# A change to a kernel

A Trainium2 kernel in raw Bass. Each change is traced through the code before it is run; then its result is given, and at the end why.

## The kernel

This version passes the check below. Parts that the changes do not touch are left out, as marked.

~~~python
import concourse.bass as bass
from concourse import mybir
from contextlib import ExitStack
def gnn_program(nc, A, out):
    fp32 = mybir.dt.float32
    i32 = mybir.dt.int32
    ALU = mybir.AluOpType
    ACT = mybir.ActivationFunctionType
    AX = mybir.AxisListType
    P = 128
    N = out.shape[0]
    ED = A["edge_attr_64"].shape[0]
    K = A["src"].shape[2]
    CH = A["src"].shape[0]
    TILES = K * CH
    PAIRS = CH // 2
    GR = -(-K // 2)
    NP = A["x_cols"].shape[1]
    Q = 4
    BLK = Q * P
    NS = NP // BLK
    H, F = 8, 16
    FW = F + 1
    MW = H * FW
    SW = MW + H
    RW = SW + H
    JH = H * K
    S1 = K + 1
    NB = N // 64 + 1
    NBLK = -(-N // P)
    QN = [min(Q, NBLK - Q * s) for s in range(NS)]
    BATCH = [(0, 4), (4, 8), (8, 12), (12, K)]
    HALF = 8
    BIG = float(2 ** 100)
    SLOPE = 0.2
    EPS_LN = 1e-5
    PIECES = 4
    PIECE = TILES // PIECES
    JOIN = 2 * H * S1 + 2 * JH
    ctx = ExitStack()
    with ctx:
        def sb(name, shape, dt=fp32):
            return ctx.enter_context(nc.sbuf_tensor(name, shape, dt))
        counters = []
        def sem(name, counter=False):
            s = ctx.enter_context(nc.semaphore(name))
            if counter:
                counters.append(s)
            return s
        def chunk_sem(name):
            return sem(name, counter=True)
        def dram(name, shape, dt=fp32):
            return nc.dram_tensor(name, shape, dt, kind="Internal").ap()
# ... lines 54 to 60 left out
        G = sb("G", [P, 2, K, SW])
# ... lines 62 to 67 left out
        EF = HALF * P
        shared = sb("shared", [P, NB * P + 2 * EF])
        btab = shared[:, 0:NB * P].rearrange("p (j f) -> p j f", j=NB)
        ef = shared[:, NB * P:NB * P + 2 * EF].rearrange("p (b n) -> p b n", b=2)
        taken = [0]
        def part(n):
            o = taken[0]
            taken[0] += n
            return shared[:, o:o + n]
# ... lines 77 to 96 left out
        s_hid = part(2 * BLK).rearrange("p (r n) -> p r n", r=2)
        assert taken[0] <= NB * P + 2 * EF
        taken[0] = some_at
        NH = NBLK * H
# ... lines 101 to 103 left out
        own_rows = part(3 * Q * MW).rearrange("p (r q n) -> p r q n", r=3, q=Q)
        assert taken[0] <= NB * P + 2 * EF
        scratch = msg[:, :, :, :].rearrange("p b k n -> p (b k n)")
        gflat = G[:, :, :, :].rearrange("p b k n -> p (b k n)")
        mflat = memb[:, :, :].rearrange("p b n -> p (b n)")
        tflat = membT[:, :, :].rearrange("p k n -> p (k n)")
        def ring(flat, at, count, width=BLK):
            return flat[:, at:at + count * width].rearrange("p (r n) -> p r n", r=count)
        s_r, s_y, s_t = (ring(gflat, 2 * k * BLK, 2) for k in range(3))
        tab = ring(scratch, 0, 2, Q * RW).rearrange("p r (q n) -> p r q n", q=Q)
        s_new = ring(scratch, 2 * Q * RW, 3)
        s_x, s_base = ring(mflat, 0, 3), ring(mflat, 3 * BLK, 2)
        s_xb = ring(tflat, 0, 3)
        assert 2 * Q * RW + 3 * BLK <= 2 * K * SW and 5 * BLK <= 2 * K * P and 3 * BLK <= K * P
        def rowsof(a):
            return a.rearrange("p (q f) -> p q f", f=P)
        stats = sb("stats", [P, Q, 6])
        mv = sb("mv", [P, 2, 2, Q, 2])
        varn = sb("varn", [P, 2, 2, Q])
        rstd = sb("rstd", [P, 2, 2, Q])
        shift = sb("shift", [P, 2, 2, Q])
        minus_half = sb("minus_half", [P, Q])
        bnst = sb("bnst", [P, NS, 6])
        bnmv = sb("bnmv", [P, 2])
        bnsc = sb("bnsc", [P, 3])
        ident = sb("ident", [P, P])
        ones = sb("ones", [P, P])
        iota = sb("iota", [P, P])
        head8 = sb("head8", [P, H])
        head4 = sb("head4", [P, H])
        w1e = sb("w1e", [P, P])
        w2u = sb("w2u", [P, P])
        u1 = sb("u1", [P, 2, P])
        u2 = sb("u2", [P, P])
        wsk = sb("wsk", [P, P])
        wext = sb("wext", [P, 3, RW])
        atts = sb("atts", [P, 6, H])
        reps = sb("reps", [P, 6, P])
        biasrep = sb("biasrep", [P, 3, RW])
        b2_u1 = sb("b2_u1", [1, P])
        COL = {n: k for k, n in enumerate(
            ["L0_gnn_c1", "L0_gnn_b2", "L3_gnn_bias", "L3_gnn_gamma", "L3_gnn_beta", "L1_gnn_att_src",
             "L1_gnn_att_dst", "L2_gnn_attn_l", "L2_gnn_attn_r", "L3_gnn_att_src", "L3_gnn_att_dst",
             "L2_gnn_b_src", "L2_gnn_b_dst"])}
        REP = ["L0_gnn_gamma", "L1_gnn_ln_g", "L0_gnn_c2", "L1_gnn_gat_bias", "L0_gnn_beta", "L1_gnn_ln_b"]
        cols = sb("cols", [P, len(COL)])
        def col(name):
            return cols[:, COL[name]:COL[name] + 1]
        acc_flat = acc[:, :, :].rearrange("p w n -> p (w n)")
        TE = K * P + 1
        t_int = acc_flat[0:CH, 0:TE].bitcast(i32)
        t_flt = acc_flat[0:CH, TE:2 * TE]
        t_marks = acc_flat[0:CH, 2 * TE:2 * TE + 3 * K * P].rearrange("p (m n) -> p m n", m=3)
        TO = 2 * TE + 3 * K * P
        t_dst = acc_flat[:, TO:TO + TILES].bitcast(i32)
        TJ = TO + TILES
        t_join = acc_flat[0:CH, TJ:TJ + JOIN]
        t_small = acc_flat[0:CH, TJ + JOIN:TJ + JOIN + 8 * S1].rearrange("p (m k) -> p m k", m=8)
        TW = TJ + JOIN + 8 * S1
        t_skip = acc_flat[:, TW:TW + P]
        SO = 4 * BLK
# ... lines 165 to 171 left out
        ps = ctx.enter_context(nc.psum_tensor("ps", [P, 8, BLK], fp32))
# ... lines 173 to 189 left out
        gather_paced = sem("gather_paced")
        built = sem("constants_built")
        cleared = sem("weights_cleared")
        spread_in = sem("spread_weights_loaded")
# ... lines 194 to 227 left out
        fac_out, fac_spread, fac_used = (chunk_sem(f"factor_{w}") for w in ("turned", "spread", "applied"))
        max_first, max_ready, softened = chunk_sem("maxima_with_carry"), chunk_sem("maxima_ready"), chunk_sem("scores_softened")
        diff_ready, wgt_ready, wgt_turned = chunk_sem("differences_ready"), chunk_sem("weights_ready"), chunk_sem("weights_turned")
        maxf_ready, maxf_turned, maxf_kept = (chunk_sem(f"first_maxima_{w}") for w in ("ready", "turned", "kept"))
        row_clear = sem("run_slots_cleared")
        x_in = [sem(f"n_rows_loaded{r}") for r in range(3)]
        own_in = [sem(f"n_own_rows_loaded{r}") for r in range(3)]
        xnew_stored = [sem(f"n_new_rows_stored{r}") for r in range(3)]
        stored = [sem(f"n_table_rows_stored{r}") for r in range(2)]
        n_counts, n_some_out, n_some_in, n_some_row = (sem(f"n0_{w}") for w in (
            "counts", "flags_turned", "flags_kept", "flags_in_a_row"))
        n_agg, n_aggT_out, n_aggT_in, n_hid_out, n_hid_in = (sem(f"n0_{w}") for w in (
            "means", "means_turned", "means_kept", "hidden_out", "hidden"))
        n_dm, n_w, n_sel = (sem(f"n1_{w}") for w in ("differences", "weights", "shares"))
        n_upd, n_base, n_xb, n_read = (sem(f"n_{w}") for w in ("update_out", "base_ready", "residual_ready", "rows_read"))
        n_var, n_rstd, n_shift = ([sem(f"n_{w}{k}") for k in range(2)] for w in ("variance", "deviation", "shift"))
        n_y, n_xnew, n_newT, n_kept = (sem(f"n_{w}") for w in ("inner_ready", "new_rows", "turned", "turned_kept"))
        n_tab_out, n_tab_in, n_adt = (sem(f"n_{w}") for w in ("table_out", "table_ready", "target_scores_kept"))
        nvec, pvec = sem("node_vector_step"), sem("node_pool_step")
        b_feat, b_in = sem("b_feature"), sem("b_kept")
        bn_var, bn_rstd, bn_ready = sem("batch_variance"), sem("batch_deviation"), sem("batch_statistics")
        f_relu, f_res = sem("f_relu"), sem("f_residual")
        block = ctx.enter_context(nc.Block())
        N_LOADS = 13 + len(COL) + len(REP)
        N_BUILT = 10
        XP = [0, 3, 6, 9, NS]
        STEP_TABLES, STEP_ATT = 11, 12
        INNER, OUTER = 2 * NS, 3 * NS
        SLOTS = range(-3, NS + 4)
        PART = 4
        def at(t, late):
            return t - late if 0 <= t - late < NS else None
        def cols_of(s):
            return slice(s * BLK, s * BLK + QN[s] * P)
        def even(s, a, b):
            return acc[:, 8 * s + 1:8 * s + 2 * QN[s]:2, a:b]
        def odd_low(s, a, b):
            return acc[0:64, 8 * s:8 * s + 2 * QN[s] - 1:2, a:b]
        def odd_high(s, a, b):
            return acc[64:P, 8 * s + 2:8 * s + 2 * QN[s] + 1:2, a:b]
        PARTS = [(0, PART * Q), (PART * Q, NBLK)]
        def shares(m, s):
            return sel[:, m, s * Q * H:(s * Q + QN[s]) * H].rearrange("p (q h) -> p q h", h=H)
        def ring_uses(g, count):
            return g // count
        def past(l, c):
            return 2 + CH * l + c
        def gpast(l, c):
            return 2 + CH * (l - 1) + c
        @block.sync
        def _(sp):
            n_in = [0]
            def load(dst, src, s=loaded):
                sp.dma_start(dst, src).then_inc(s, 16)
                n_in[0] += s is loaded
            for k in range(4):
                d = slice(XP[k] * BLK, XP[k + 1] * BLK)
                load(xT[:, d], A["x_cols"][:, d], x_loaded[k])
                if k == 0:
                    for h in range(2):
                        load(w1[:, h, :], A["L0_gnn_W1"][h * P:(h + 1) * P, :], first_loaded)
                    load(b1rep, A["L0_gnn_b1"].rearrange("(o n) -> o n", o=1).to_broadcast([P, P]), first_loaded)
                    load(t_dst, A["dst_cols"], first_loaded)
            load(t_int, A["dst_rows"])
            for counter in counters:
                sp.sem_inc(counter, 1)
            def load_indices(l, c, b):
                sp.dma_start(idx[:, b, :], A["src"][bass.ds(c, 1), :, :]
                             .rearrange("o p k -> p (o k)")).then_inc(idx_loaded[b], 16)
            def load_edge_features(c, b):
                t0 = c * (K * P)
                sp.dma_start(ef[0:ED, b, :], A["edge_attr_64"][:, bass.ds(t0, EF)]).then_inc(ef_loaded[b], 16)
                sp.dma_start(ef[ED:2 * ED, b, 0:K * P - EF],
                             A["edge_attr_64"][:, bass.ds(t0 + EF, K * P - EF)]).then_inc(ef_loaded[b], 16)
            for b in range(2):
                load_indices(0, b, b)
                load_edge_features(b, b)
            for h in range(2):
                load(w1e[h * ED:(h + 1) * ED, :], A["L0_gnn_W1"][2 * P:2 * P + ED, :])
            load(w2t, A["L0_gnn_W2T"])
            for h in range(2):
                load(u1[:, h, :], A["L0_gnn_U1"][h * P:(h + 1) * P, :])
            load(u2[:, :], A["L0_gnn_U2"])
            load(wsk[:, :], A["L1_gnn_skip_W"])
            for k, name in enumerate(("L1_gnn_WT", "L2_gnn_W_srcT", "L2_gnn_W_dstT", "L3_gnn_WT")):
                load(wT[:, k, :], A[name])
            for name, k in COL.items():
                load(cols[:, k:k + 1], A[name].rearrange("(p o) -> p o", o=1))
            for k, name in enumerate(REP):
                load(reps[:, k, :], A[name].rearrange("(o n) -> o n", o=1).to_broadcast([P, P]))
            load(t_skip, A["L1_gnn_skip_b"].rearrange("(o n) -> o n", o=1).to_broadcast([P, P]))
            assert n_in[0] == N_LOADS, n_in
            sp.wait_ge(cleared, 1)
            for k, name in enumerate(("L1_gnn_W", "L2_gnn_W_val", "L3_gnn_W")):
                load(wext[:, k, 0:MW].rearrange("p (h f) -> p h f", h=H)[:, :, 0:F],
                     A[name].rearrange("p (h f) -> p h f", h=H), spread_in)
            load(t_bias[:, 1, 0:MW].rearrange("p (h f) -> p h f", h=H)[:, :, 0:F],
                 A["L2_gnn_b_val"].rearrange("(o h f) -> o h f", o=1, h=H), spread_in)
            def store_first(s):
                sp.wait_ge(row0_ready, s + 1)
                sp.dma_start(rows[0][s * BLK:(s + 1) * BLK, :].rearrange("(q p) c -> p q c", p=P),
                             rowsof(scratch[:, (s % 4) * BLK:(s % 4 + 1) * BLK])).then_inc(row0_stored[s % 4], 16)
            for s in range(NS):
                store_first(s)
            sp.wait_ge(step, STEP_TABLES)
            for m in range(3):
                sp.dma_start(marks_all.rearrange("(c k) (m n) -> m c k n", k=K, m=3)[m],
                             t_marks[:, m, :].rearrange("c (k n) -> c k n", k=K)).then_inc(tables_in, 16)
            sp.dma_start(joins_all, t_join).then_inc(tables_in, 16)
            def load_marks(l, c, b):
                sp.dma_start(marks[0:JH, b, :], marks_all[bass.ds(c * K, K), :].unsqueeze(0)
                             .to_broadcast([H, K, 3 * P])).then_inc(marks_loaded[b], 16)
                sp.dma_start(join[0:1, b, :], joins_all[bass.ds(c, 1), :]).then_inc(marks_loaded[b], 16)
            def edges(l, c, b, h, last=False):
                if last:
                    return
                sp.wait_ge(gathered[l][b], 16 * K * (h + 1))
                load_indices(l, c + 2, b)
                if l == 0:
                    sp.wait_ge(pre_ready[3], past(0, c))
                    load_edge_features(c + 2, b)
                else:
                    sp.wait_ge(max_ready, gpast(l, c))
                    sp.wait_ge(maxf_ready, gpast(l, c))
# ... lines 352 to 368 left out
            def store_features(l, s):
                g = NS * l + s
                n, r = QN[s], g % 3
                sp.wait_ge(n_xnew, g + 1)
                sp.dma_start(xrows[l + 1][s * BLK:s * BLK + n * P, :].rearrange("(q p) c -> p q c", p=P),
                             rowsof(s_new[:, r, 0:n * P])).then_inc(xnew_stored[r], 16)
            def store_table(l, s):
                g = NS * l + s
                n, r = QN[s], g % 2
                sp.wait_ge(n_tab_in, g + 1)
                sp.dma_start(rows[l + 1][s * BLK:s * BLK + n * P, :].rearrange("(q p) c -> p q c", p=P),
                             tab[:, r, 0:n, 0:SW]).then_inc(stored[r], 16)
# ... lines 381 to 431 left out
        def _(pool):
            nc.gpsimd.memset(ones[:, :], 1.0).then_inc(built, 1)
            nc.gpsimd.iota(iota[:, :], [[1, P]], base=0, channel_multiplier=0,
                           allow_small_or_imprecise_dtypes=True).then_inc(built, 1)
            nc.gpsimd.memset(wext[:, :, :], 0.0)
            nc.gpsimd.memset(t_bias, 0.0).then_inc(built, 1)
            pool.wait_ge(built, 3)
            nc.gpsimd.memset(t_bias[:, :, 0:MW].rearrange("p l (h f) -> p l h f", h=H)[:, :, :, F], 1.0).then_inc(built, 1)
            pool.wait_ge(built, 4)
            pool.sem_inc(cleared, 1)
            nc.gpsimd.affine_select(out=ident[:, :], in_=ones[:, :], compare_op=ALU.is_equal, fill=0.0, base=0,
                                    pattern=[[-1, P]], channel_multiplier=1).then_inc(built, 1)
            nc.gpsimd.affine_select(out=head8[:, :], in_=ones[:, 0:H], compare_op=ALU.is_ge, fill=0.0,
                                    base=0, pattern=[[-F, H]], channel_multiplier=1).then_inc(built, 1)
            pool.wait_ge(built, 6)
            nc.gpsimd.affine_select(out=head8[:, :], in_=head8[:, :], compare_op=ALU.is_ge, fill=0.0,
                                    base=F - 1, pattern=[[F, H]], channel_multiplier=-1).then_inc(built, 1)
            nc.gpsimd.affine_select(out=head4[:, :].rearrange("p (a b) -> p a b", b=2), in_=ones[:, 0:H]
                                    .rearrange("p (a b) -> p a b", b=2), compare_op=ALU.is_ge, fill=0.0,
                                    base=0, pattern=[[-2 * F, H // 2], [0, 2]], channel_multiplier=1).then_inc(built, 1)
            pool.wait_ge(built, 8)
            nc.gpsimd.affine_select(out=head4[:, :].rearrange("p (a b) -> p a b", b=2), in_=head4[:, :]
                                    .rearrange("p (a b) -> p a b", b=2), compare_op=ALU.is_ge, fill=0.0,
                                    base=2 * F - 1, pattern=[[2 * F, H // 2], [0, 2]],
                                    channel_multiplier=-1).then_inc(built, 1)
            nc.gpsimd.memset(minus_half[:, :], -0.5).then_inc(built, 1)
            def edges(l, c, b, h, early=False):
                pool.wait_ge(idx_loaded[b], 16 * (PAIRS * l + h + 1))
                if not early:
                    pool.wait_ge(messages, past(l, c - 2))
                pool.sem_inc(gather_paced, 1)
                for t in range(K):
                    nc.gpsimd.indirect_dma_start(
                        G[:, b, t, 0:rows[l].shape[1]], None, rows[l],
                        bass.IndirectOffsetOnAxis(idx[:, b, t:t + 1], 0)).then_inc(gathered[l][b], 16)
            paced = [0]
            def then(ins):
                paced[0] += 1
                ins.then_inc(pvec, 1)
                pool.wait_ge(pvec, paced[0])
            def addends(l, s):
# ... lines 473 to 476 left out
                def rep(k):
                    return reps[:, k, :].unsqueeze(1).to_broadcast([P, n, P])
# ... lines 479 to 483 left out
                else:
                    pool.wait_ge(own_in[x], 16 * (len([k for k in range(NS, g) if k % 3 == x]) + 1))
                    pool.wait_ge(n_sel, 1 if s < PART else 2)
                    then(nc.gpsimd.tensor_tensor(
                        s_base[:, g % 2, 0:n * P].rearrange("p (q h f) -> p q h f", q=n, h=H),
# ... lines 489 to 494 left out
            def power(k, l, s):
                g = NS * l + s
                pool.wait_ge(n_var[k], g + 1)
                if s >= 2:
                    pool.wait_ge((n_y, n_xnew)[k], g - 1)
                n = QN[s]
                nc.gpsimd.tensor_tensor(rstd[:, k, g % 2, 0:n], varn[:, k, g % 2, 0:n], minus_half[:, 0:n],
                                        ALU.pow).then_inc(n_rstd[k], 1)
            def node_stage(l):
                for t in SLOTS:
                    if l < 2:
                        s = at(t, 0)
                        if s is not None:
                            power(0, l, s)
                        s = at(t, -1)
                        if s is not None:
                            addends(l, s)
                    s = at(t, 0)
                    if s is not None:
                        power(1, l, s)
# ... lines 515 to 540 left out
        def _(pe):
# ... lines 542 to 552 left out
            for j in range(NBLK + 1):
                k = j // 4
                if j % 4 == 0 and k >= 2:
                    pe.wait_ge(btab_ready, k - 1)
                last = mm(ps[:, 6 + k % 2, (j % 4) * P:(j % 4 + 1) * P], xT[:, P * j:P * (j + 1)], w1[:, 1, :],
                          start=True, stop=True)
                if j % 4 == 3 or j == NBLK:
                    last.then_inc(btab_out, 1)
            def late_setup():
                pe.wait_ge(loaded, 16 * N_LOADS)
                pe.wait_ge(spread_in, 64)
                pe.wait_ge(step, STEP_ATT)
                for k, w in enumerate((0, 0, 1, 2, 3, 3)):
                    mm(ps[:, 7, k * H:(k + 1) * H], wT[:, w, :], atts[:, k, :], start=True, stop=True)
                mm(ps[0:1, 7, 48:56], col("L2_gnn_b_src"), atts[:, 2, :], start=True, stop=True)
                mm(ps[0:1, 7, 56:64], col("L2_gnn_b_dst"), atts[:, 3, :], start=True, stop=True)
                mm(ps[0:1, 7, 64:192], col("L0_gnn_b2"), u1[:, 1, :], start=True, stop=True)
                mm(ps[:, 7, 192:320], w2t, u1[:, 1, :], start=True, stop=True).then_inc(setup_pe, 1)
                pe.wait_ge(setup_copied, 1)
                mm(ps[:, 7, 0:3 * RW], ones[0:1, :], t_bias.rearrange("p l n -> p (l n)"),
                   start=True, stop=True).then_inc(setup_pe, 1)
                pe.wait_ge(setup_copied, 2)
            def turn(l, c, b, batches):
                if 0 in batches:
                    pe.wait_ge(memb_ready, past(l, c))
                for j in batches:
                    if j < 2:
                        pe.wait_ge(turned_kept[j + 2], past(l, c - 1))
                    else:
                        pe.wait_ge(turned_kept[j - 2], past(l, c))
                    for k in range(*BATCH[j]):
# ... lines 584 to 586 left out
                    last.then_inc(turned[j], 1)
            def sums(l, c, b, width, parts):
                if c is not None:
                    pe.wait_ge(added[GR - 1], past(l, c - 1))
                for k in range(K):
                    if l == 0 and k in (0, 4, 8, 12):
                        pe.wait_ge(hidden[k // 4], past(0, c))
                    last = mm(ps_sum[k // 2][:, 0:width], memb[:, b, k * P:(k + 1) * P],
                              msg[:, b, k, 0:width], start=k % 2 == 0, stop=k % 2 == 1 or k == K - 1)
                last.then_inc(summed, 1)
            def window_numbers(c):
                return nc.values_load_multi_w_load_instructions(
                    jtab[0:1, bass.ds(c * GR, GR)], engines=(pe.engine,), min_val=0, max_val=NB - 1,
                    skip_runtime_bounds_check_because="targets are node numbers")[1]
            def pre(c, b, j, win):
                pe.wait_ge(turned_kept[j], past(0, c))
                if j < 2:
                    pe.wait_ge(pre_added[j + 2], past(0, c - 1))
                else:
                    pe.wait_ge(pre_added[j - 2], past(0, c))
                for k in range(*BATCH[j]):
                    o = ps_pre[j % 2][:, (k - BATCH[j][0]) * P:(k - BATCH[j][0] + 1) * P]
                    mm(o, membT[:, k, :], btab[:, bass.ds(win[k // 2], 1), :].rearrange("p o f -> p (o f)"),
                       start=True, stop=False)
                    low = k < HALF
                    e = ef[0:ED, b, k * P:(k + 1) * P] if low else ef[ED:2 * ED, b, (k - HALF) * P:(k - HALF + 1) * P]
                    w = w1e[0:ED, :] if low else w1e[ED:2 * ED, :]
                    last = mm(o, e, w, start=False, stop=True)
                last.then_inc(pre_ready[j], 1)
            def mlp(c, b, h, ahead=True):
                win = window_numbers(c)
                pe.wait_ge(ef_loaded[b], 32 * (h + 1))
                pre(c, b, 0, win)
                pre(c, b, 1, win)
                if ahead:
                    turn(0, c + 1, 1 - b, (0, 1))
                pre(c, b, 2, win)
                if ahead:
                    turn(0, c + 1, 1 - b, (2,))
                pre(c, b, 3, win)
                if ahead:
                    turn(0, c + 1, 1 - b, (3,))
                sums(0, c, b, P + 1, None)
            def target_scores(l, c, b, k0, k1):
                if k0 == 0:
                    pe.wait_ge(adz_ready, gpast(l, c))
                for j in range(4):
                    if k0 <= BATCH[j][0] < k1:
                        pe.wait_ge(turned_kept[j], past(l, c))
                for k in range(k0, k1):
                    last = mm(ps_sc[b][0:JH, :], adz[:, k // 2, K - 1 - k:K - 1 - k + JH], membT[:, k, :],
                              start=k == 0, stop=False)
                if k1 == K:
                    last.then_inc(dst_done, 1)
            def attention(l, c, b, ahead=True):
                pe.wait_ge(sc_kept, gpast(l, c))
                mm(ps_sc[b][0:JH, :], sflat[:, :], ident[:, :], start=False, stop=True).then_inc(sc_ready, 1)
                if ahead:
                    turn(l, c + 1, 1 - b, (0, 1))
                pe.wait_ge(seg_all, gpast(l, c))
                for w, e, s in ((0, P - 1, 1), (1, 0, 0)):
                    last = mm(ps_run[:, w * H * S1:(w + 1) * H * S1].rearrange("p (h k) -> p h k", h=H)[:, :, s:s + K],
                              segm[0:JH, e:e + 1], ident[0:JH, 0:JH].rearrange("p (h k) -> p h k", h=H),
                              start=True, stop=True)
# ... lines 651 to 655 left out
                for w in range(2):
                    last = mm(ps_col[0:JH, w:w + 1], carry[0:1, w * JH:(w + 1) * JH], ones[0:1, 0:1],
                              start=True, stop=True)
                last.then_inc(carry_out, 1)
# ... lines 660 to 669 left out
                pe.wait_ge(fac_less, gpast(l, c))
                mm(ps_fac, memb[0:1, b, 0:P], factor[0:1, 2 * H:4 * H], start=True, stop=True).then_inc(fac_out, 1)
                pe.wait_ge(messages, past(l, c))
                if l == 1:
                    pe.wait_ge(maxf_kept, gpast(l, c))
                sums(l, c, b, SW if l == 1 else MW, None)
            def edges(l, c, b, h, ahead=True):
                if l == 0:
                    mlp(c, b, h, ahead)
                else:
                    attention(l, c, b, ahead)
            def turn_means(s):
                pe.wait_ge(n_agg, s + 1)
                if s:
                    pe.wait_ge(n_aggT_in, s)
                for q in range(QN[s]):
                    last = nc.tensor.transpose(n_aggT[:, q * P:(q + 1) * P], acc[:, 2 * (Q * s + q) + 1, 0:P], ident[:, :])
                last.then_inc(n_aggT_out, 1)
            def hidden_products(s):
                d = cols_of(s)
                n = QN[s] * P
                if s:
                    pe.wait_ge(n_hid_in, s)
                mm(n_hidden[:, 0:n], u1[:, 0, :], xT[:, d], start=True, stop=False)
                if s == 0:
                    pe.wait_ge(n_some_row, 32)
                mm(n_hidden[:, 0:n], b2_u1[0:1, :], some_row[0:1, d], start=False, stop=False)
                pe.wait_ge(n_aggT_in, s + 1)
                mm(n_hidden[:, 0:n], w2u[:, :], s_agg[:, s % 2, 0:n], start=False, stop=True).then_inc(n_hid_out, 1)
            def update(l, s):
                g = NS * l + s
# ... lines 701 to 712 left out
            def turn_rows(l, s):
                g = NS * l + s
                pe.wait_ge(n_xnew, g + 1)
                if s:
                    pe.wait_ge(n_kept, g)
                for q in range(QN[s]):
                    f = slice(q * P, (q + 1) * P)
                    last = nc.tensor.transpose(n_turned[:, f], s_new[:, g % 3, f], ident[:, :])
                last.then_inc(n_newT, 1)
            def table_products(l, s):
                g = NS * l + s
                pe.wait_ge(n_kept, g + 1)
                if s:
                    pe.wait_ge(n_tab_in, g)
                for q in range(QN[s]):
                    n = s * BLK + q * P
                    last = mm(n_tab[q // 2][:, (q % 2) * RW:(q % 2 + 1) * RW], xT[:, n:n + P], wext[:, l, :],
                              start=True, stop=True)
                last.then_inc(n_tab_out, 1)
# ... lines 732 to 784 left out
        def _(act):
            def copy(dst, src):
                return nc.scalar.activation(dst, src, ACT.Copy)
# ... lines 788 to 796 left out
            def keep_turned(l, c, j):
                act.wait_ge(turned[j], past(l, c))
                if l == 0:
                    act.wait_ge(pre_ready[j], past(l, c - 1))
                k0, k1 = BATCH[j]
                copy(membT[:, k0:k1, :], ps_mT[j % 2][:, 0:(k1 - k0) * P].rearrange("p (k n) -> p k n", k=k1 - k0)
                     ).then_inc(turned_kept[j], 1)
            def window_numbers(c):
                return nc.values_load_multi_w_load_instructions(
                    jtab[0:1, bass.ds(c * GR, GR)], engines=(act.engine,), min_val=0, max_val=NB - 1,
                    skip_runtime_bounds_check_because="targets are node numbers")[1]
            def pad_scores(l, c):
                win = window_numbers(c)
                act.wait_ge(dst_done, gpast(l, c - 1))
                for g in range(GR):
                    last = copy(adz[:, g, K - 1:K - 1 + JH].rearrange("p (h k) -> p h k", k=K)[:, :, 0],
                                adt[:, bass.ds(win[g] + 1, 1), :].rearrange("p o h -> p (o h)"))
                last.then_inc(adz_ready, 1)
            def relu(c, b, j):
                act.wait_ge(pre_added[j], past(0, c))
                m = msg[:, b, BATCH[j][0]:BATCH[j][1], 0:P]
                nc.scalar.activation(m, m, ACT.Relu).then_inc(hidden[j], 1)
            def mlp(c, b, ahead=True):
                for j in range(4):
                    relu(c, b, j)
                    if ahead and j == 1:
                        keep_turned(0, c + 1, 0)
                        keep_turned(0, c + 1, 1)
                    if ahead and j > 1:
                        keep_turned(0, c + 1, j)
# ... lines 827 to 849 left out
            def edges(l, c, b, h, ahead=True):
                if l == 0:
                    mlp(c, b, ahead)
                else:
                    attention(l, c, b, h, ahead)
            def normalise(dst, src, k, r, n, signal):
                for q in range(n):
                    f = slice(q * P, (q + 1) * P)
                    last = nc.scalar.activation(dst[:, f], src[:, f], ACT.Identity, bias=shift[:, k, r, q:q + 1],
                                                scale=rstd[:, k, r, q:q + 1])
                last.then_inc(signal, 1)
            def keep_means(s):
                act.wait_ge(n_aggT_out, s + 1)
                if s >= 2:
                    act.wait_ge(n_hid_out, s - 1)
                n = QN[s] * P
                copy(s_agg[:, s % 2, 0:n], n_aggT[:, 0:n]).then_inc(n_aggT_in, 1)
            def keep_hidden(s):
                act.wait_ge(n_hid_out, s + 1)
                if s >= 2:
                    act.wait_ge(n_upd, s - 1)
                n = QN[s] * P
                nc.scalar.activation(s_hid[:, s % 2, 0:n], n_hidden[:, 0:n], ACT.Relu,
                                     bias=col("L0_gnn_c1")).then_inc(n_hid_in, 1)
            def inner(l, s):
                g = NS * l + s
                act.wait_ge(n_shift[0], g + 1)
                if s >= 2:
                    act.wait_ge(n_var[1], g - 1)
                normalise(s_y[:, g % 2, :], s_r[:, g % 2, :], 0, g % 2, QN[s], n_y)
            def outer(l, s):
                g = NS * l + s
                act.wait_ge(n_shift[1], g + 1)
                if s >= 3:
                    act.wait_ge(n_newT, g - 2)
                if g >= 3 and l < 2:
                    act.wait_ge(xnew_stored[g % 3], 16 * ring_uses(g, 3))
                normalise(s_new[:, g % 3, :], s_t[:, g % 2, :], 1, g % 2, QN[s], n_xnew)
            def keep_rows(l, s):
                g = NS * l + s
                act.wait_ge(n_newT, g + 1)
                copy(xT[:, cols_of(s)], n_turned[:, 0:QN[s] * P]).then_inc(n_kept, 1)
            def keep_scores(l, s):
                g = NS * l + s
                n = QN[s]
                act.wait_ge(n_tab_in, g + 1)
                ad = tab[:, g % 2, 0:n, SW:RW]
                if l == 0:
                    copy(own_src[:, s * Q:s * Q + n, :], tab[:, g % 2, 0:n, MW:SW])
                copy(adt[:, 8 * s + 1:8 * s + 2 * n:2, :], ad)
                copy(adt[0:64, 8 * s:8 * s + 2 * n - 1:2, :], ad[0:64])
                copy(adt[64:P, 8 * s + 2:8 * s + 2 * n + 1:2, :], ad[64:P]).then_inc(n_adt, 1)
            def own_weights(part):
                j0, j1 = PARTS[part]
                act.wait_ge(n_dm, part + 1)
                e = sel[:, :, j0 * H:j1 * H]
                nc.scalar.activation(e, e, ACT.Exp).then_inc(n_w, 1)
# ... lines 907 to 933 left out
            for l in range(4):
# ... lines 935 to 944 left out
                with act.Fori(0, PAIRS - 1) as i:
                    edges(l, 2 * i + 1, 1, i)
                    edges(l, 2 * i + 2, 0, i + 1)
                edges(l, CH - 1, 1, PAIRS - 1, ahead=False)
            for s in range(NS):
                act.wait_ge(n_newT, OUTER + s + 1)
# ... lines 951 to 954 left out
            def batch_normalise(s):
                if s >= 2:
                    act.wait_ge(f_res, s - 1)
                n = QN[s] * P
                nc.scalar.activation(s_y[:, s % 2, 0:n], acc_flat[:, s * BLK:s * BLK + n], ACT.Relu, bias=bnsc[:, 1:2],
                                     scale=bnsc[:, 0:1]).then_inc(f_relu, 1)
            def last_rows(s):
                g = INNER + s
                act.wait_ge(n_shift[0], g + 1)
                if s >= 3:
                    act.wait_ge(xnew_stored[g % 3], 16 * ring_uses(g, 3))
                normalise(s_new[:, g % 3, :], ps[:, s % 2, :], 0, s % 2, QN[s], n_xnew)
            for t in SLOTS:
                s = at(t, -2)
                if s is not None:
                    batch_normalise(s)
                s = at(t, 1)
                if s is not None:
                    last_rows(s)
        @block.vector
        def _(dve):
            tt, ts, stt = nc.vector.tensor_tensor, nc.vector.tensor_scalar, nc.vector.scalar_tensor_tensor
            scan = nc.vector.tensor_tensor_scan
            done = [0]
            def link(ins):
                done[0] += 1
                ins.then_inc(step, 1)
                dve.wait_ge(step, done[0])
            dve.wait_ge(first_loaded, 16 * 4)
            link(ts(jtab[0:1, :].rearrange("p (c g) -> p c g", c=CH),
                    t_dst[0:1, :].rearrange("p (c k) -> p c k", c=CH)[:, :, 0:K:2], 6, None, ALU.arith_shift_right))
            link(ts(t_dst, t_dst, P - 1, None, ALU.bitwise_and))
            link(nc.vector.tensor_copy(rel[:, :], t_dst))
            def first_rows(s):
                dve.wait_ge(row0_out, s + 1)
                if s >= 4:
                    dve.wait_ge(row0_stored[s % 4], 16 * (s // 4))
                tt(rowsof(scratch[:, (s % 4) * BLK:(s % 4 + 1) * BLK]), rowsof(ps[:, s % 2, :]),
                   b1rep.unsqueeze(1).to_broadcast([P, Q, P]), ALU.add).then_inc(row0_ready, 1)
            for s in range(NS):
                first_rows(s)
            def make_membership(l, c, b):
                r = rel[:, bass.ds(c * K, K)].unsqueeze(2).to_broadcast([P, K, P])
                w = ps_iota.unsqueeze(1).to_broadcast([P, K, P])
                dve.wait_ge(summed, past(l, c - 2))
                tt(memb[:, b, :].rearrange("p (k n) -> p k n", k=K), r, w,
                   ALU.is_equal).then_inc(memb_ready, 1)
            def late_setup():
                dve.wait_ge(built, N_BUILT)
                for k, (m, name) in enumerate(((head4, "L1_gnn_att_src"), (head4, "L1_gnn_att_dst"), (head4, "L2_gnn_attn_l"),
                                               (head4, "L2_gnn_attn_r"), (head8, "L3_gnn_att_src"), (head8, "L3_gnn_att_dst"))):
                    o = ts(atts[:, k, :], m[:, :], col(name), None, ALU.mult)
                link(tt(reps[:, 3, :], reps[:, 3, :], t_skip, ALU.add))
            def tables():
                link(nc.vector.tensor_copy(t_flt, t_int))
                by_tile = t_flt[:, 1:TE].rearrange("p (k n) -> p k n", k=K)
                m3 = t_marks[:, :, :]
# ... lines 1012 to 1014 left out
                tt(m3[:, 2, :].rearrange("p (k n) -> p k n", k=K), by_tile, by_tile[:, :, P - 1:P].to_broadcast([CH, K, P]),
                   ALU.not_equal)
                link(nc.vector.memset(m3[:, 0, 0:1], 1.0))
                link(ts(m3, m3, -BIG, None, ALU.mult))
                first, last = by_tile[:, :, 0], by_tile[:, :, P - 1]
                before = t_flt[:, 0:1]
                cont, single, both, back = (t_small[:, m, 0:K] for m in (2, 3, 4, 5))
                nxt = t_small[:, 6, 0:K]
                tt(cont[:, 0:1], first[:, 0:1], before, ALU.is_equal)
                nc.vector.memset(nxt, 0.0)
                tt(single, first, last, ALU.is_equal)
                link(tt(cont[:, 1:K], first[:, 1:K], last[:, 0:K - 1], ALU.is_equal))
                link(nc.vector.tensor_copy(nxt[:, 0:K - 1], cont[:, 1:K]))
                tt(both, single, cont, ALU.mult)
                link(tt(back, single, nxt, ALU.mult))
                link(nc.vector.memset(t_join, -BIG))
                fwd = t_join[:, 0:H * S1].rearrange("p (h k) -> p h k", h=H)
                bwd = t_join[:, H * S1:2 * H * S1].rearrange("p (h k) -> p h k", h=H)
                c_in = t_join[:, 2 * H * S1:2 * H * S1 + JH].rearrange("p (h k) -> p h k", h=H)
                c_back = t_join[:, 2 * H * S1 + JH:JOIN].rearrange("p (h k) -> p h k", h=H)
                for k, (dst, src) in enumerate(((fwd[:, :, 1:S1], both), (bwd[:, :, 0:K], back), (c_in, cont), (c_back, nxt))):
                    o = ts(dst, src.unsqueeze(1).to_broadcast([CH, H, K]), 1.0, BIG, ALU.subtract, ALU.mult)
                link(o)
                assert done[0] == STEP_TABLES, done
            def extend_weights():
                dve.wait_ge(setup_pe, 1)
                nc.vector.tensor_copy(wext[:, :, MW:RW], ps[:, 7, 0:6 * H].rearrange("p (l n) -> p l n", l=3))
                nc.vector.tensor_copy(t_bias[:, 1, MW:RW], ps[0:1, 7, 48:64])
                nc.vector.tensor_copy(b2_u1[0:1, :], ps[0:1, 7, 64:192])
                nc.vector.tensor_copy(w2u[:, :], ps[:, 7, 192:320]).then_inc(setup_copied, 1)
                dve.wait_ge(setup_pe, 2)
                nc.vector.tensor_copy(biasrep[:, :, :].rearrange("p l n -> p (l n)"), ps[:, 7, 0:3 * RW]).then_inc(setup_copied, 1)
            def window_numbers(c):
                return nc.values_load_multi_w_load_instructions(
                    jtab[0:1, bass.ds(c * GR, GR)], engines=(dve.engine,), min_val=0, max_val=NB - 1,
                    skip_runtime_bounds_check_because="targets are node numbers")[1]
            def keep_factor(l, c):
                dve.wait_ge(fac_out, gpast(l, c))
                ts(fspread[:, :], ps_fac, 1.0, None, ALU.add).then_inc(fac_spread, 1)
            def rescale(l, c, win):
                dve.wait_ge(fac_spread, gpast(l, c))
                two = acc[:, bass.ds(win[0], 2), :]
                dve.wait_ge(added[GR - 1], past(l, c - 1))
                if l == 1:
                    tt(two[:, :, MW:SW], two[:, :, MW:SW], fspread[:, H:2 * H].unsqueeze(1).to_broadcast([P, 2, H]), ALU.mult)
                a = two[:, :, 0:MW].rearrange("p w (h c) -> p w h c", h=H)
                tt(a, a, fspread[:, 0:H].unsqueeze(1).unsqueeze(3).to_broadcast([P, 2, H, FW]), ALU.mult).then_inc(fac_used, 1)
            def add_sums(l, c, win, g0, g1):
                width = (P + 1, SW, MW, MW)[l]
                for g in range(g0, g1):
                    if g == 0 and l:
                        dve.wait_ge(fac_used, gpast(l, c))
                    else:
                        dve.wait_ge(added[g - 1], past(l, c) if g else past(l, c - 1))
                    a = acc[:, bass.ds(win[g] + 1, 1), 0:width].rearrange("p o n -> p (o n)")
                    tt(a, a, ps_sum[g][:, 0:width], ALU.add).then_inc(added[g], 1)
            def mlp(c, b, h, prev=True, ahead=True):
                if ahead:
                    make_membership(0, c + 1, 1 - b)
                if prev:
                    win = window_numbers(c - 1)
                    dve.wait_ge(summed, past(0, c - 1))
                    add_sums(0, c - 1, win, 0, GR)
                dve.wait_ge(gathered[0][b], 16 * K * (h + 1))
                for j in range(4):
                    k0, k1 = BATCH[j]
                    dve.wait_ge(pre_ready[j], past(0, c))
                    o = tt(msg[:, b, k0:k1, 0:P], G[:, b, k0:k1, 0:P],
                           ps_pre[j % 2][:, 0:(k1 - k0) * P].rearrange("p (k f) -> p k f", k=k1 - k0),
                           ALU.add)
                    o.then_inc(pre_added[j], 1)
                dve.wait_ge(pre_added[3], past(0, c))
                dve.sem_inc(messages, 1)
            def hk(a):
                return a.rearrange("p (h k) -> p h k", h=H)
            def attention(l, c, b, h, prev=True, ahead=True):
# ... lines 1091 to 1107 left out
                HS = H * S1
# ... lines 1109 to 1115 left out
                dve.wait_ge(run_back, gpast(l, c))
                nc.vector.tensor_copy(hk(ps_run[:, 0:HS])[:, :, 0], hk(fwd)[:, :, K]).then_inc(run_kept, 1)
                both = runs[0:1, 0:2 * (HS + 1)].rearrange("p (w n) -> p w n", w=2)[:, :, 0:HS]
                both = both.rearrange("p w (h k) -> p w h k", h=H)[:, :, :, 0:K]
# ... lines 1120 to 1124 left out
                c0 = hk(carry[0:1, 0:JH])[:, :, 0]
                nc.vector.tensor_copy(factor[0:1, 0:H], c0).then_inc(fac_max, 1)
                tt(factor[0:1, H:2 * H], c0, hk(bwd)[:, :, 0], ALU.max).then_inc(fac_raw, 1)
                dve.wait_ge(fac_max, gpast(l, c))
# ... lines 1129 to 1160 left out
            def edges(l, c, b, h, prev=True, ahead=True):
                if l == 0:
                    mlp(c, b, h, prev, ahead)
                else:
                    attention(l, c, b, h, prev, ahead)
            def finish_edges(l):
                win = window_numbers(CH - 1)
                dve.wait_ge(summed, past(l, CH - 1))
                if l:
                    keep_factor(l, CH - 1)
                    rescale(l, CH - 1, win)
                add_sums(l, CH - 1, win, 0, GR)
                dve.wait_ge(added[GR - 1], past(l, CH - 1))
            count = [0]
            def then(ins):
                count[0] += 1
                ins.then_inc(nvec, 1)
                dve.wait_ge(nvec, count[0])
            def moments(src, k, r, n, signal):
                for q in range(n):
                    o = nc.vector.bn_stats(stats[:, q, :], src[:, q * P:(q + 1) * P])
                then(o)
                for q in range(n):
                    o = nc.vector.bn_aggr(mv[:, k, r, q, :], stats[:, q, :])
                then(o)
                ts(varn[:, k, r, 0:n], mv[:, k, r, 0:n, 1], EPS_LN, None, ALU.add).then_inc(signal, 1)
            def shifts(k, r, n, ready, value, signal):
                dve.wait_ge(ready, value)
                stt(shift[:, k, r, 0:n], mv[:, k, r, 0:n, 0], -1.0, rstd[:, k, r, 0:n], ALU.mult,
                    ALU.mult).then_inc(signal, 1)
            def of_heads(a, n=F):
                return a.rearrange("p q (h f) -> p q h f", h=H)[:, :, :, 0:n]
            def all_sums(dst, a, j0, j1, step=1):
                def cols_at(p0, p1, i):
                    v = acc[p0:p1, 2 * j0 + i:2 * j1 + i - 1:2, :]
                    return v[:, :, a] if step == 1 else v[:, :, 0:MW].rearrange("p j (h f) -> p j h f", h=H)[:, :, :, a]
                tt(dst[0:64], cols_at(0, 64, 1), cols_at(0, 64, 0), ALU.add)
                then(tt(dst[64:P], cols_at(64, P, 1), cols_at(64, P, 2), ALU.add))
            def both_halves(s, a, b):
                e = even(s, a, b)
                tt(e[0:64], e[0:64], odd_low(s, a, b), ALU.add)
                then(tt(e[64:P], e[64:P], odd_high(s, a, b), ALU.add))
                return e
            def by_head(a):
                return a.rearrange("p (j h) -> p j h", h=H)
            def counts_of_all():
                nc.vector.memset(adt[0:64, 2 * NBLK:2 * NBLK + 1, :], 0.0)
                number, inverse, some = (counts[:, m, :] for m in range(3))
                all_sums(number, P, 0, NBLK)
                then(ts(inverse, number, 1.0, None, ALU.max))
                then(nc.vector.reciprocal(inverse, inverse))
                tt(some, number, inverse, ALU.mult).then_inc(n_counts, 1)
# ... lines 1213 to 1226 left out
            def own_shares(part):
                j0, j1 = PARTS[part]
                d = slice(j0 * H, j1 * H)
                n = (j1 - j0) * H
                z = zsum[:, d]
                dve.wait_ge(n_w, part + 1)
                then(tt(z, z, sel[:, 1, d], ALU.mult))
                then(stt(z, z, 1e-16, sel[:, 0, d], ALU.add, ALU.add))
                then(nc.vector.reciprocal(z, z))
                o = tt(sel[:, :, d], sel[:, :, d], zsum[:, d].unsqueeze(1).to_broadcast([P, 2, n]), ALU.mult)
                o.then_inc(n_sel, 1)
                dve.wait_ge(n_sel, part + 1)
            def inverse_weights(add, least):
                all_sums(by_head(zsum), F, 0, NBLK, FW)
                if add:
                    then(ts(zsum, zsum, add, least, ALU.add, ALU.max))
                else:
                    then(ts(zsum, zsum, least, None, ALU.max))
                then(nc.vector.reciprocal(zsum, zsum))
            def weighed(e, w, dst=None):
                n = w.shape[1]
                f = of_heads(e)
                return tt(f if dst is None else dst, f, w.unsqueeze(3).to_broadcast([P, n, H, F]), ALU.mult)
            def wide(a, n):
                return a.rearrange("p (q h f) -> p q h f", q=n, h=H)
            def weights_of(s):
                return zsum[:, s * Q * H:(s * Q + QN[s]) * H].rearrange("p (q h) -> p q h", h=H)
            def means(s):
                e = both_halves(s, 0, P)
                inv = counts[:, 1, s * Q:s * Q + QN[s]].unsqueeze(2).to_broadcast([P, QN[s], P])
                tt(e, e, inv, ALU.mult).then_inc(n_agg, 1)
            def shared_sums(s):
                then(weighed(both_halves(s, 0, MW), shares(1, s)))
            def update(l, s):
                g = NS * l + s
                n, r = QN[s], g % 2
                if s >= 2:
                    dve.wait_ge(n_y, g - 1)
                dve.wait_ge(n_base, g + 1)
                dve.wait_ge(n_upd, g + 1)
                d = s_r[:, r, 0:n * P]
                then(tt(d, n_update[:, 0:n * P], s_base[:, r, 0:n * P], ALU.add))
                if l:
                    then(tt(wide(d, n), wide(d, n), of_heads(even(s, 0, MW)), ALU.add))
                moments(d, 0, r, n, n_var[0])
# ... lines 1272 to 1288 left out
            def value_sums(s):
                g = NS * 2 + s
                if s >= 2:
                    dve.wait_ge(n_xnew, g - 1)
                then(weighed(both_halves(s, 0, MW), weights_of(s), wide(s_t[:, g % 2, 0:QN[s] * P], QN[s])))
            def table(l, s):
                g = NS * l + s
                n, r = QN[s], g % 2
                if g >= 2:
                    dve.wait_ge(stored[r], 16 * ring_uses(g, 2))
                    dve.wait_ge(n_adt, g - 1)
                dve.wait_ge(n_tab_out, g + 1)
                for h in range(-(-n // 2)):
                    m = min(2, n - 2 * h)
                    o = tt(tab[:, r, 2 * h:2 * h + m, :], n_tab[h][:, 0:m * RW].rearrange("p (q n) -> p q n", q=m),
                           biasrep[:, l, :].unsqueeze(1).to_broadcast([P, m, RW]), ALU.add)
                o.then_inc(n_tab_in, 1)
# ... lines 1306 to 1342 left out
            for l in range(4):
                if l:
                    node_stage(l - 1)
                    nc.vector.memset(adz[:, :, :], 0.0).then_inc(adz_clear, 1)
                    nc.vector.memset(factor[0:1, 3 * H:4 * H], -1.0).then_inc(row_clear, 1)
                    nc.vector.memset(ps_run, -BIG).then_inc(row_clear, 1)
                    dve.wait_ge(row_clear, 2 * l)
                if l == 0:
# ... lines 1351 to 1358 left out
                    link(nc.vector.memset(msg[:, :, :, P:P + 1], 1.0))
                    dve.wait_ge(built, N_BUILT)
                    dve.wait_ge(btab_ready, NBLK // 4 + 1)
                else:
                    dve.wait_ge(n_adt, NS * l)
                nc.vector.tensor_copy(ps_iota, iota[:, :]).then_inc(iota_kept, 1)
                dve.wait_ge(iota_kept, l + 1)
                make_membership(l, 0, 0)
                nc.vector.memset(acc[:, :, :], 0.0).then_inc(acc_clear, 1)
                dve.wait_ge(acc_clear, l + 1)
                edges(l, 0, 0, 0, prev=False)
# ... lines 1370 to 1409 left out
def _lay(a, pad, value):
    import numpy as np
    return np.pad(a, [(0, pad)] + [(0, 0)] * (a.ndim - 1), constant_values=value)
def kernel(**inputs):
# ... lines 1414 to 1416 left out
    P, K = 128, 13
# ... lines 1418 to 1439 left out
    before = np.concatenate([np.full((1, 1), -1, rows.dtype), rows[:-1, -1:]])
# ... lines 1441 to 1444 left out
    for name, v in arrays.items():
        aps[name] = nc.dram_tensor(f"in_{name}", v.shape, mybir.dt.from_np(v.dtype), kind="ExternalInput").ap()
        fed[f"in_{name}"] = v
    out = nc.dram_tensor("out", (n, P), mybir.dt.float32, kind="ExternalOutput").ap()
# ... lines 1449 to 1452 left out
~~~

## The check

Each version is built for the chip and then run in the instruction-level simulator with its race detector on. The run must end, and the outputs must be finite and agree with the reference within bounds. A version can fail by a data race, a semaphore race, a deadlock, NaN or inf, wrong values, a read of memory that it has not written, or a refusal by the build. The simulator fills memory that was never written with NaN and refuses most reads of bytes that still belong to an earlier tile.

## Change 1, to the kernel above

~~~diff
--- before.py
+++ after.py
@@ -131,7 +131,7 @@
         iota = sb("iota", [P, P])
         head8 = sb("head8", [P, H])
         head4 = sb("head4", [P, H])
-        w1e = sb("w1e", [P, P])
+        w1e = sb("w1e", [P, 2, P])
         w2u = sb("w2u", [P, P])
         u1 = sb("u1", [P, 2, P])
         u2 = sb("u2", [P, P])
@@ -251,7 +251,7 @@
         N_LOADS = 13 + len(COL) + len(REP)
         N_BUILT = 10
         XP = [0, 3, 6, 9, NS]
-        STEP_TABLES, STEP_ATT = 11, 12
+        STEP_TABLES, STEP_ATT = 14, 15
         INNER, OUTER = 2 * NS, 3 * NS
         SLOTS = range(-3, NS + 4)
         PART = 4
@@ -303,7 +303,7 @@
                 load_indices(0, b, b)
                 load_edge_features(b, b)
             for h in range(2):
-                load(w1e[h * ED:(h + 1) * ED, :], A["L0_gnn_W1"][2 * P:2 * P + ED, :])
+                load(w1e[h * ED:(h + 1) * ED, h, :], A["L0_gnn_W1"][2 * P:2 * P + ED, :])
             load(w2t, A["L0_gnn_W2T"])
             for h in range(2):
                 load(u1[:, h, :], A["L0_gnn_U1"][h * P:(h + 1) * P, :])
@@ -608,10 +608,8 @@
                     o = ps_pre[j % 2][:, (k - BATCH[j][0]) * P:(k - BATCH[j][0] + 1) * P]
                     mm(o, membT[:, k, :], btab[:, bass.ds(win[k // 2], 1), :].rearrange("p o f -> p (o f)"),
                        start=True, stop=False)
-                    low = k < HALF
-                    e = ef[0:ED, b, k * P:(k + 1) * P] if low else ef[ED:2 * ED, b, (k - HALF) * P:(k - HALF + 1) * P]
-                    w = w1e[0:ED, :] if low else w1e[ED:2 * ED, :]
-                    last = mm(o, e, w, start=False, stop=True)
+                    h = k // HALF
+                    last = mm(o, ef[:, b, (k - h * HALF) * P:(k - h * HALF + 1) * P], w1e[:, h, :], start=False, stop=True)
                 last.then_inc(pre_ready[j], 1)
             def mlp(c, b, h, ahead=True):
                 win = window_numbers(c)
@@ -980,6 +978,9 @@
                 done[0] += 1
                 ins.then_inc(step, 1)
                 dve.wait_ge(step, done[0])
+            for h in range(2):
+                link(nc.vector.memset(w1e[(1 - h) * ED:(2 - h) * ED, h, :], 0.0))
+            link(nc.vector.memset(ef[ED:2 * ED, :, K * P - EF:EF], 0.0))
             dve.wait_ge(first_loaded, 16 * 4)
             link(ts(jtab[0:1, :].rearrange("p (c g) -> p c g", c=CH),
                     t_dst[0:1, :].rearrange("p (c k) -> p c k", c=CH)[:, :, 0:K:2], 6, None, ALU.arith_shift_right))
~~~

### Trace

1. The hunks in order.
   - `w1e` goes from `[P, P]` to `[P, 2, P]`, which is 512 bytes more per partition.
   - `STEP_TABLES, STEP_ATT` go from 11, 12 to 14, 15 (semaphore `step`).
   - The two `w1e` loads now target `w1e[h*ED:(h+1)*ED, h, :]`.
   - `pre` uses one matmul over all 128 rows of `ef` and of `w1e[:, h, :]`, with `h = k // HALF`. It still writes the same `ps_pre` bank slice.
   - The vector block starts with three linked memsets: two on `w1e` and one on `ef[ED:2*ED, :, K*P-EF:EF]`.

2. Sizes. K=13, P=128, EF=8*128=1024, K*P=1664, so K*P-EF=640. `edge_attr_64` gives ED, which the name puts at 64. The pair `[0:ED]`, `[ED:2*ED]` then fills all 128 partitions. The shape itself is not printed. With a smaller ED the partitions past 2*ED would be unwritten, so this is a residual risk. ED=64 is taken from here.

3. Who writes `w1e`? The load with h=0 covers partitions 0..63 of plane 0, and h=1 covers 64..127 of plane 1. The memset with h=0 is `w1e[64:128, 0, :]`, and with h=1 it is `w1e[0:64, 1, :]`. Together the four cover every byte, and no two touch the same byte. The DMA and the memset are unordered but disjoint, so no race follows. `N_LOADS` still counts two loads, so the assert `n_in[0] == N_LOADS` is unaffected.

4. Who writes `ef`? For each b, rows 0..63 get columns 0..1023 and rows 64..127 get columns 0..639, each by its own DMA adding 16. The memset writes rows 64..127, columns 640..1023, for both b. It is disjoint from the loads that SP issues early. Every byte of `ef` then has a writer before use, provided the matmul is ordered after them (step 7).

5. Matmul arithmetic.
   - k=0: h=0, columns 0..127. Rows 0..63 are tile 0's features times W1e. Rows 64..127 are tile 8's features times the zero half of plane 0. The result is tile 0's product.
   - k=5: columns 640..767. The upper rows are memset zeros times zeros. Without the memset these would be never-written bytes times 0, but the line closes that.
   - k=7: columns 896..1023, again zeros above.
   - k=8: h=1, columns 0..127. The lower rows are tile 0's features times zero, and the upper rows are tile 8's features times W1e.
   - k=12: columns 512..639, the last loaded ones.
   
   All the extra products are finite zeros. The batches (0,4), (4,8), (8,12), (12,13) leave the output slice as before. The local `h` in `pre` shadows nothing that is used there.

6. Is the extra half still valid when read, and safe from overwriting? `mlp` waits `ef_loaded[b] >= 32*(h+1)`. That is the full count of both DMAs: 32 on the first use of a buffer, 64 on the second. SP reloads buffer b only after `pre_ready[3] >= past(0, c)`, which is raised by the last matmul of k=12. TensorE matmuls complete in order by the Trainium skill's TensorE page, so the k=8..12 reads of the lower rows are also finished. The last chunks use the same waits. The zero columns are never touched by `load_edge_features` and so persist through all chunks.

7. Are the memsets ordered before PE reads them? Each memset passes through `link`, which increments `step` and waits on DVE. PE's `late_setup` waits `step >= 15`, past values 1, 2, 3, and waits `loaded >= 16*N_LOADS` for the two `w1e` loads. Its placement before the edge loop is in left-out lines. A second path exists: `turned_kept[j]` for chunk 0 follows `turned`, which follows `memb_ready`. DVE raises that in `make_membership`, after the three links. The `ef` and `w1e` zeros are covered by both paths.

8. The count of `step`. Before the change there were three links (`jtab`, `t_dst`, `rel`). In `tables` there are `t_flt`, the m3 memset, the m3 scale, `cont`, the `nxt` copy, `back`, the `t_join` memset and `o`, which is eight. The total is 11, matching the old constant, so the lines left out there hold no link. With three more the total is 14, and the assert `done[0] == STEP_TABLES` holds. The `link` on `reps` in `late_setup` becomes 15, equal to `STEP_ATT`. SP's wait at 14 still means that the tables are ready. A bare number waited on in unseen lines would release three links early, but none is printed.

9. Do the three links at the front of the DVE stream stall anything? They wait only for their own increments, before `first_loaded`. No other engine has to act, so no cycle arises.

10. Does the `ef` memset clobber a live buffer in `shared`? `s_hid` and `own_rows` are parts of `shared`, and they are used in the node stage after the layer 0 edges. `btab` ends at column NB*P, and `ef` begins there. The early setup operands are not shown being allocated in lines left out. The `SO = 4 * BLK` offset right after the `acc_flat` carving suggests another store, but this stays unseen. `pre` runs only for l == 0, so no later reader of the zeros exists.

11. Legality. The memsets are fp32 in SBUF, starting at partition 64 or 0, with 64 partitions. The `ef` pattern is partition, b, column, with later dims along the row. The matmul has 128 contraction rows, stationary `[128,128]`, moving `[128,128]` and output 128 columns inside one bank. Both operands start at partition 0. The accumulation group is still `start=True, stop=False` followed by `start=False, stop=True` back to back per slice, so no other clear comes between them. The 512-byte growth is small and the total cannot be formed.

12. Weighing. No certain fault was found. The riskiest new access is the read of `ef[64:128, b, 640:1024]` for k=5..7. It is closed by `link(nc.vector.memset(ef[ED:2*ED, :, K*P-EF:EF], 0.0))` together with PE's wait chain. What remains is ED, unseen `step` waits and the SBUF total. The forecast is a pass.

Verdict before the run: it passes the check (chance of passing: 88 in 100).

### Result

The version passed the check. It also gave the right result on a Trainium2 chip.

## Why change 1 passed

A near version failed with a semaphore race:

~~~text
SemaphoreRace: Pool (I-793) waits for semaphore $111 constants_built >= 3, which can be met by Pool (I-788) (incremented it to 1), DVE (I-6648) (incremented it to 2), DVE (I-6649) (incremented it to 3) and also by Pool (I-788) (incremented it to 1), Pool (I-789) (incremented it to 4), Pool (I-791) (incremented it to 6): on hardware the wait may pass after either.
~~~

From that version to this one:

~~~diff
--- before.py
+++ after.py
@@ -250,7 +250,7 @@
         block = ctx.enter_context(nc.Block())
         N_LOADS = 13 + len(COL) + len(REP)
-        N_BUILT = 13
+        N_BUILT = 10
         XP = [0, 3, 6, 9, NS]
-        STEP_TABLES, STEP_ATT = 11, 12
+        STEP_TABLES, STEP_ATT = 14, 15
         INNER, OUTER = 2 * NS, 3 * NS
         SLOTS = range(-3, NS + 4)
@@ -980,6 +980,6 @@
                 dve.wait_ge(step, done[0])
             for h in range(2):
-                nc.vector.memset(w1e[(1 - h) * ED:(2 - h) * ED, h, :], 0.0).then_inc(built, 1)
-            nc.vector.memset(ef[ED:2 * ED, :, K * P - EF:EF], 0.0).then_inc(built, 1)
+                link(nc.vector.memset(w1e[(1 - h) * ED:(2 - h) * ED, h, :], 0.0))
+            link(nc.vector.memset(ef[ED:2 * ED, :, K * P - EF:EF], 0.0))
             dve.wait_ge(first_loaded, 16 * 4)
             link(ts(jtab[0:1, :].rearrange("p (c g) -> p c g", c=CH),
~~~

The change adds three vector-engine writes ahead of counted waits, so the easiest thing to break is whose semaphore they raise. Here each goes through `link`: `ins.then_inc(step, 1)`, then `dve.wait_ge(step, done[0])`. Every printed increment of `step` is in this one helper on DVE, each confirmed before the next. The constants follow: 3 + 3 + 8 = 14 at the assert, 15 after the `reps` add, matching `STEP_TABLES, STEP_ATT = 14, 15`.

The near version put `.then_inc(built, 1)` on the memsets and set `N_BUILT = 13`. The final total was right: 10 Pool increments plus 3. But Pool also waits at intermediate values. The message names Pool's wait for `constants_built >= 3`, met by one Pool and two DVE increments or by three Pool ones. So 3 no longer proves that the `t_bias` memset is complete. Later comes `pool.wait_ge(built, 4)` before `pool.sem_inc(cleared, 1)`, which could likewise let SP load `wext` while Pool still clears it (likely, not run). The deciding rule, which the message applies: an increment that a wait does not count, but that could help to meet it in place of one that it counts, must be ordered after that wait or after the increments that it counts.

The zeros still precede the matmuls: `link` precedes `make_membership`, and PE reaches `pre` through `memb_ready`, `turned` and `turned_kept`.

The trace in hindsight. The forecast was right. Step 8 decided it: 3 + 8 + 3 = 14 and then 15, so both constants fit. Step 7 supplied the order before PE's first read, and step 9 that the new links depend on no other engine. The trace never asked whether another engine raises `step`, which is the very point the near version fails on; the printed code shows only `link` doing so. Step 2 took ED = 64 from a name, step 10's remark on `SO` was a guess, and steps 7, 8 and 10 touched left-out lines. The passing run settles in the simulator the doubts about ED, unseen `step` waits, overlap inside `shared` and space; the chip's right result supports the same.

To carry over. When added initialisation on another engine signals an existing semaphore, check every intermediate wait on it, not only the final total: unordered increments from a second engine can meet a threshold meant for the first engine's work.
